# A change to a kernel

A Trainium2 kernel in raw Bass. Each change is traced through the code before it is run; then its result is given, and at the end why.

## The inputs

The reference program's inputs, by name, type and shape:

~~~text
x: float32 [32, 128, 128]
cond_1024: float32 [32, 128]
L0_cond_Wx: float32 [128, 512]
L0_cond_Wh: float32 [128, 512]
L0_cond_b: float32 [512]
L0_ffn_norm_weight: float32 [128]
L0_ffn_router_w: float32 [8, 128]
L0_ffn_sw1: float32 [128, 512]
L0_ffn_sb1: float32 [512]
L0_ffn_sw2: float32 [512, 128]
L0_ffn_sb2: float32 [128]
L0_ffn_ew1: float32 [8, 128, 512]
L0_ffn_eb1: float32 [8, 512]
L0_ffn_ew2: float32 [8, 512, 128]
L0_ffn_eb2: float32 [8, 128]
~~~

## The kernel

This version passes the check below. Parts that the changes do not touch are left out, as marked.

~~~python
import concourse.bass as bass
from concourse import mybir
from contextlib import ExitStack
F32 = mybir.dt.float32
F32R = mybir.dt.float32r
I32 = mybir.dt.int32
BF16 = mybir.dt.bfloat16
F16 = mybir.dt.float16
ALU = mybir.AluOpType
ACT = mybir.ActivationFunctionType
AX = mybir.AxisListType
N = 32
T = 128
D = 128
HID = 512
E = 8
X = E + 1
KT = HID // 128
GATES = 4
GS = 128 // N
STEPS = 16
TOK = STEPS * N
NG = STEPS // GS
CHUNKS = T // STEPS
TILES = X * KT
LEAD = 4
LAG = 3
ZB = 3
WRING = 5
RING = 6
H_SCALE = 2.0 ** 12
WH_SCALE = 2.0 ** 14
WH_LEAST = 2.0 ** -40
EPS_RMS = 1e-8
EPS_TOP = 1e-6
ROW_B1 = 0
ROW_B2 = ROW_B1 + TILES
ROW_NW = ROW_B2 + X
ROW_RW = ROW_NW + 1
ROWS = ROW_RW + E
def wait(eng, sem, value):
    if not isinstance(value, int) or value > 0:
        eng.wait_ge(sem, value)
class Segment:
    def __init__(self, ffn, lstm, base, start=LEAD, lead=LEAD, last=False, has_final=True):
        self.ffn, self.lstm, self.base = ffn, lstm, base
        self.first, self.last, self.tail = ffn is None, last, lstm is None
        self.has_final = has_final
        self.start, self.end = start, STEPS + lead
        self.before = STEPS + start
# ... lines 51 to 57 left out
        for l in self.steps:
# ... lines 59 to 66 left out
            if l == start + 1 and ffn is not None:
                self.spare.append("comb")
    def tiles_at(self, l):
        if self.ffn is None or l < self.start:
            return range(0)
        n = self.end - self.start
        return range(TILES * (l - self.start) // n, TILES * (l - self.start + 1) // n)
    def first_layer(self, l):
        return list(range(LAG if l == self.start and self.ffn is not None else 0)) + [
            j + LAG for j in self.tiles_at(l) if j + LAG < TILES]
    def held_back(self, l):
        return [j for j in self.first_layer(l)[-1:] if j < TILES - 1]
    def beside(self, l):
        return self.held_back(l - 1) + ([1] if self.opening(l) else [])
    def taken_on(self, l):
        return [j for j in self.first_layer(l) if j not in self.held_back(l) and not (self.opening(l) and j < 2)]
    def opening(self, l):
        return [0] if l == self.start and self.ffn is not None else []
    def weighed_at(self, l):
        return [j // KT - 1 for j in self.tiles_at(l) if j >= KT and j % KT == 1]
    def has_step(self, l):
        return not self.tail and not (self.last and l >= STEPS)
    def transposes_x(self, l):
        return not self.tail and not self.last and l == STEPS - GS
    def primes(self, l):
        k = l // GS + 1
        if self.tail or (self.last and k >= NG) or l % GS not in (1, 2):
            return None
        return k, range(0, 2) if l % GS == 1 else range(2, GATES)
    def use(self, name):
        return self.base + self.spare.index(name)
    def step(self, l):
        return self.lstm * STEPS + l
def adaln_ffn_kernel(nc, x, cond, Wx, Wh, b, nw, rw, sw1, sb1, sw2, sb2, ew1, eb1, ew2, eb2, out):
    ctx = ExitStack()
    with ctx:
        def sb(name, shape, dt=F32):
            return ctx.enter_context(nc.sbuf_tensor(name, shape, dt))
        def ps(name):
            return ctx.enter_context(nc.psum_tensor(name, [128, 512], F32))
        def sem(name):
            return ctx.enter_context(nc.semaphore(name))
        x_chunk = sb("x_chunk", [128, GS, D])
        x_t = sb("x_t", [D, TOK])
# ... lines 111 to 142 left out
        before = sb("before", [128, E, E])
# ... lines 144 to 151 left out
        comb = sb("comb", [128, E, NG])
        comb_rows = sb("comb_rows", [E * NG, 128])
# ... lines 154 to 162 left out
        weighted = [sb(f"weighted{s}", [128, TOK]) for s in range(2)]
        acc = sb("acc", [128, TOK])
        summed = sb("summed", [128, TOK])
# ... lines 166 to 168 left out
        spare_ps = ps("spare_ps")
# ... lines 170 to 186 left out
        s_spare = sem("spare_written")
        s_spare_read = sem("spare_read")
# ... lines 189 to 197 left out
        s_h = sem("h_done")
# ... lines 199 to 202 left out
        s_hi = sem("h_hi_done")
        s_lo = sem("h_lo_done")
        s_l2 = sem("h_used")
        s_wt = sem("weighted_done")
        s_acc = sem("acc_done")
# ... lines 208 to 216 left out
        s_xlo = sem("xn_lo_done")
# ... lines 218 to 221 left out
        ROUTE = 7
        UNITS = 8
        UNIT_WH, UNIT_WH_HALF, UNIT_WX, UNIT_WX_HALF, UNIT_TANH = range(5)
        BIAS_STEPS = 3
        WH_STEPS = 3
        PARAM_STEPS = 7
        block = ctx.enter_context(nc.Block())
        FIRST_LEAD = 2
        intro = Segment(None, 0, 0, start=0, lead=FIRST_LEAD, has_final=False)
# ... lines 231 to 233 left out
        LOOP_END = CHUNKS - 2
        def looped(i):
            return Segment(i, i + 1, (i - 1) * loop_uses + loop_base)
        late = Segment(CHUNKS - 2, CHUNKS - 1, loop_base + (LOOP_END - 1) * loop_uses, last=True)
        outro = Segment(CHUNKS - 1, None, late.base + len(late.spare))
        FINAL_USE = outro.base + len(outro.spare)
        def run(eng, segment):
            segment(intro)
            segment(early)
            with eng.Fori(1, LOOP_END) as i:
                segment(looped(i))
            segment(late)
            segment(outro)
        comb_dram = nc.dram_tensor("comb_scratch", (CHUNKS, E * TOK), F32, kind="Internal").ap()
        def by_step(tile):
            return tile[:, :].rearrange("p (g t n) -> p g t n", g=NG, t=GS)
        def by_group(tile):
            return tile[:, :].rearrange("p (t n g) -> p g t n", t=GS, n=N)
# ... lines 252 to 254 left out
        def _(sp):
            def load_x(c):
                sp.dma_start(x_chunk[:, :, :].rearrange("p t d -> p (t d)"), x_by_chunk[c]).then_inc(s_x, 16)
            def load_residual(c):
                sp.dma_start(x_res[:, :, :].rearrange("p t d -> p (t d)"), x_by_chunk[c]).then_inc(s_res, 16)
            def store(c):
                sp.dma_start(out_by_chunk[c], out_sb[:, :, :].rearrange("p t d -> p (t d)")).then_inc(s_out, 16)
            rows = [(ROW_B1, sb1.rearrange("(j p) -> j p", p=128)), (ROW_B1 + KT, eb1.rearrange("e (j p) -> (e j) p", p=128)),
                    (ROW_B2, sb2.rearrange("(a p) -> a p", a=1)), (ROW_B2 + 1, eb2),
                    (ROW_NW, nw.rearrange("(a p) -> a p", a=1)), (ROW_RW, rw)]
            load_x(0)
            sp.dma_start(h0_in[:, :], cond).then_inc(s_h0, 16)
            for r, src in rows:
                sp.dma_start(params_in[r:r + src.shape[0], :], src).then_inc(s_params_in, 16)
            def load_expert(n):
                w1, w2 = (sw1, sw2) if n == 0 else (ew1[n - 1], ew2[n - 1])
                sp.dma_start(w_raw[n % WRING][:, 0, :], w1).then_inc(s_w[n], 16)
                sp.dma_start(w_raw[n % WRING][:, 1, :].rearrange("p (j o) -> p j o", j=KT),
                             w2.rearrange("(j p) o -> p j o", p=128)).then_inc(s_w[n], 16)
            for n in range(WRING):
                load_expert(n)
            def segment(g):
                if not g.tail and not g.last:
                    sp.wait_ge(s_spare, g.use("x_first") + 1 if g.first else g.base)
                    load_x(g.lstm + 1)
                for l in g.steps:
                    if l == g.start + 1 and g.ffn is not None:
                        sp.wait_ge(s_spare_read, g.use("comb") + 1)
                        sp.dma_start(comb_dram[g.ffn].rearrange("(r t) -> r t", t=128), comb_rows[:, :]).then_inc(s_row, 16)
                        sp.wait_ge(s_row, (g.ffn + 1) * 16)
                        for half in range(2):
                            wait(sp, s_wt, g.ffn * X - (0 if half else E // 2))
                            sp.dma_start(comb_bc[:, half * E // 2:(half + 1) * E // 2, :].rearrange("p e t -> p (e t)"),
                                         comb_dram[g.ffn, half * E // 2 * TOK:(half + 1) * E // 2 * TOK].partition_broadcast(128)
                                         ).then_inc(s_bc[half], 16)
                    if l == g.start + 2 and g.ffn is not None:
                        if g.has_final:
                            sp.wait_ge(s_spare_read, g.use("final") + 1)
                            store(g.ffn - 1)
                        load_residual(g.ffn)
                    n = WRING + l // 2 - 1
                    if g.first and l % 2 == 0 and WRING <= n < X:
                        sp.wait_ge(s_w_split, 2 * (n - WRING + 1))
                        load_expert(n)
            run(sp, segment)
            sp.wait_ge(s_spare_read, FINAL_USE + 1)
            store(CHUNKS - 1)
            sp.wait_ge(s_out, 16 * CHUNKS)
        @block.gpsimd
        def _(pool):
            count = [0]
            def ordered(ins):
                count[0] += 1
                ins.then_inc(s_const_step, 1)
                pool.wait_ge(s_const_step, count[0])
            nc.gpsimd.memset(b_rows[:, :], 0.0).then_inc(s_zeroed, 1)
            ordered(nc.gpsimd.memset(ident[:, :], 0.0))
            nc.gpsimd.affine_select(out=ident[:, :], in_=ident[:, :], compare_op=ALU.not_equal, fill=1.0, base=0,
                                    pattern=[[-1, 128]], channel_multiplier=1).then_inc(s_consts, 1)
            ordered(nc.gpsimd.memset(gate_mask[:, :, :], 0.0))
            ordered(nc.gpsimd.memset(b_scale[:, :], 0.5))
            for r in (0, 32):
                ordered(nc.gpsimd.affine_select(out=gate_mask[:, :, :], in_=gate_mask[:, :, :], compare_op=ALU.not_equal,
                                                fill=1.0, base=-r, pattern=[[-1, GATES], [0, 128]], channel_multiplier=1))
                ordered(nc.gpsimd.affine_select(out=b_scale[:, :], in_=b_scale[:, :], compare_op=ALU.not_equal,
                                                fill=1.0, base=-(r + GATES - 1), pattern=[[0, 1]], channel_multiplier=1))
            ordered(nc.gpsimd.memset(gates[0][:, GATES, :], 0.0))
            nc.gpsimd.memset(ones[:, :], 1.0).then_inc(s_consts, 1)
            ordered(nc.gpsimd.memset(before[:, :, :], 1.0))
            ordered(nc.gpsimd.affine_select(out=before[:, :, :], in_=before[:, :, :], compare_op=ALU.is_gt,
                                            fill=0.0, base=0, pattern=[[1, E], [-1, E]], channel_multiplier=0))
            nc.gpsimd.memset(minus_half[:, :], -0.5).then_inc(s_consts, 1)
            pool.wait_ge(s_consts, 3)
            def segment(g):
                for l in g.steps:
                    if l == g.take_stats_at:
                        pool.wait_ge(s_var, g.lstm + 1)
                        nc.gpsimd.tensor_tensor(rms[:, :], var[:, :], minus_half[:, :], ALU.pow).then_inc(s_rms, 1)
                        pool.wait_ge(s_rms, g.lstm + 1)
                        pool.wait_ge(s_raw, g.lstm + 1)
                        nc.gpsimd.tensor_tensor(logits[:, :, :], raw_logits[:, :, :],
                                                rms[:, :].unsqueeze(2).broadcast_to([128, NG, E]), ALU.mult).then_inc(s_logits, 1)
                    if l == g.start and g.has_final:
                        c = g.ffn - 1
                        pool.wait_ge(s_wt, (c + 1) * X)
                        pool.wait_ge(s_acc, (c + 1) * E - 1)
                        pool.wait_ge(s_spare, g.base)
                        nc.gpsimd.tensor_tensor(by_group(summed), by_step(acc), by_step(weighted[(X - 1) % 2]), ALU.add).then_inc(s_acc, 1)
                    for n in g.weighed_at(l):
                        if n > 0:
                            pool.wait_ge(s_wt, g.ffn * X + n + 1)
                            wait(pool, s_acc, g.ffn * E + n - 1)
                            nc.gpsimd.tensor_tensor(acc[:, :], acc[:, :], weighted[n % 2][:, :], ALU.add).then_inc(s_acc, 1)
                    if l == g.take_scale_at:
                        pool.wait_ge(s_route, g.lstm * ROUTE + 2)
                        nc.gpsimd.tensor_tensor(equal[:, :, :, :], equal[:, :, :, :],
                                                before[:, :, :].unsqueeze(1).broadcast_to([128, NG, E, E]), ALU.mult).then_inc(s_masked, 1)
                        pool.wait_ge(s_masked, g.lstm * 2 + 1)
                        nc.gpsimd.tensor_tensor(above[:, :, :, :], above[:, :, :, :], equal[:, :, :, :], ALU.add).then_inc(s_masked, 1)
            run(pool, segment)
        @block.scalar
        def _(act):
            act.dma_start(wh_raw[:, :], Wh).then_inc(s_wh_in, 16)
            act.dma_start(wx_raw[:, :], Wx).then_inc(s_wx_in, 16)
            act.wait_ge(s_zeroed, 1)
            for r in (0, 32):
                act.dma_start(b_rows[r:r + GATES, :], b.rearrange("(g p) -> g p", p=128)).then_inc(s_brow, 16)
            act.wait_ge(s_consts, 2)
            nc.scalar.copy(gate_maskr[:, :, :], gate_mask[:, :, :]).then_inc(s_mask, 1)
            act.wait_ge(s_wx_in, 16)
            act.wait_ge(s_unit, UNITS)
            S = (GATES - 1) * D
            nc.scalar.mul(wx[:, 0:S], wx_raw[:, 0:S], unit[:, UNIT_WX_HALF:UNIT_WX_HALF + 1])
            nc.scalar.mul(wx[:, S:], wx_raw[:, S:], unit[:, UNIT_WX:UNIT_WX + 1]).then_inc(s_wx, 1)
            def squares(g, k):
                act.wait_ge(s_hs, g.step(GS * (k + 1)))
                if k == 0 and not g.first:
                    act.wait_ge(s_copied, g.lstm)
                cols = slice(k * 128, (k + 1) * 128)
                nc.scalar.activation(h_sq[:, cols], hs[:, cols], ACT.Square).then_inc(s_sq, 1)
            def relu(g, j):
                J = g.ffn * TILES + j
                act.wait_ge(s_z, J + 1)
                wait(act, s_l2, J - RING + 1)
                bias = params[:, ROW_B1 + j:ROW_B1 + j + 1]
                if j % 2 == 0:
                    nc.scalar.activation(h_hi[j % RING][:, :], z_ps[j % ZB][:, :], ACT.Relu, bias=bias)
                nc.scalar.activation(h_full[j % RING][:, :], z_ps[j % ZB][:, :], ACT.Relu, bias=bias).then_inc(s_hf, 1)
            def segment(g):
                for l in g.steps:
                    for j in g.opening(l):
                        relu(g, j)
                    if g.has_step(l):
                        s = g.step(l)
                        act.wait_ge(s_gates, s + 1)
                        nc.scalar.activation(gates[l % 2][:, 0:GATES, :],
                                             gate_ps[(l // GS) % 2][:, :].rearrange("p (g t n) -> p g t n", g=GATES, n=N)[:, :, l % GS, :],
                                             ACT.Tanh, scale=unit[:, UNIT_TANH:UNIT_TANH + 1]).then_inc(s_gates_act, 1)
                    if not g.tail and l % GS == 0 and GS <= l <= STEPS:
                        squares(g, l // GS - 1)
                    for j in g.beside(l):
                        relu(g, j)
                    if g.has_step(l):
                        act.wait_ge(s_c, s + 1)
                        nc.scalar.activation(tanh_c[:, :], gates[(l + 1) % 2][:, GATES, :], ACT.Tanh, scale=0.5).then_inc(s_tanh_c, 1)
                    if g.first and l < 2 * X:
                        n, w = l // 2, l % 2
                        act.wait_ge(s_w[n], 32)
                        nc.scalar.copy(w_hi[:, n, w, :], w_raw[n % WRING][:, w, :]).then_inc(s_w_hi, 1)
                    for j in g.taken_on(l):
                        relu(g, j)
                    if l == g.scale_at:
                        act.wait_ge(s_logits, g.lstm + 1)
                        nc.scalar.activation(probs[:, :, :], logits[:, :, :], ACT.Sigmoid).then_inc(s_probs, 1)
            run(act, segment)
        @block.vector
        def _(dve):
            def evacuate_x():
                nc.vector.tensor_copy(by_step(x_t), by_group(spare_ps)).then_inc(s_spare_read, 1)
            def chain(sem):
                n = [0]
                def step(ins):
                    n[0] += 1
                    ins.then_inc(sem, 1)
                    dve.wait_ge(sem, n[0])
                    return n[0]
                return step
            S = (GATES - 1) * D
            dve.wait_ge(s_wh_in, 16)
            nc.vector.tensor_reduce(row_max[:, :], wh_raw[:, :], AX.X, ALU.max, apply_absolute_value=True).then_inc(s_row_max, 1)
            dve.wait_ge(s_spare, intro.use("wh_max") + 1)
            nc.vector.tensor_reduce(wh_max[:, :], spare_ps[:, 0:128], AX.X, ALU.max).then_inc(s_spare_read, 1)
            dve.wait_ge(s_spare_read, intro.use("wh_max") + 1)
            scale = chain(s_unit)
            scale(nc.vector.tensor_scalar(row_max[:, :], wh_max[:, :], WH_LEAST, None, ALU.max))
            scale(nc.vector.tensor_scalar(wh_top[:, :].bitcast(I32), row_max[:, :].bitcast(I32), 0x7F800000, None, ALU.bitwise_and))
            scale(nc.vector.reciprocal(wh_top_inv[:, :], wh_top[:, :]))
            for column, factor in ((UNIT_WH, WH_SCALE), (UNIT_WH_HALF, WH_SCALE / 2), (UNIT_WX, WH_SCALE * H_SCALE),
                                   (UNIT_WX_HALF, WH_SCALE * H_SCALE / 2)):
                nc.vector.tensor_scalar(unit[:, column:column + 1], wh_top_inv[:, :], factor, None, ALU.mult).then_inc(s_unit, 1)
            nc.vector.tensor_scalar(unit[:, UNIT_TANH:UNIT_TANH + 1], wh_top[:, :], 1.0 / (WH_SCALE * H_SCALE), None, ALU.mult).then_inc(s_unit, 1)
            dve.wait_ge(s_unit, UNITS)
            bias_step, param_step = chain(s_setup), chain(s_params)
# ... lines 438 to 440 left out
            bias_step(nc.vector.tensor_copy(b_round[:, :], b_scaled[:, :]))
            nc.vector.tensor_copy(b_parts[0:32, :], b_scaled[0:32, :])
            bias_step(nc.vector.tensor_tensor(b_parts[32:64, :], b_scaled[32:64, :], b_round[32:64, :].bitcast(F32), ALU.subtract))
            wh_step = chain(s_wh)
            nc.vector.tensor_scalar(wh[:, 0:S], wh_raw[:, 0:S], unit[:, UNIT_WH_HALF:UNIT_WH_HALF + 1], None, ALU.mult)
            wh_step(nc.vector.tensor_scalar(wh[:, S:], wh_raw[:, S:], unit[:, UNIT_WH:UNIT_WH + 1], None, ALU.mult))
            dve.wait_ge(s_spare, intro.use("x_first") + 1)
            evacuate_x()
            dve.wait_ge(s_spare, intro.use("h0") + 1)
            nc.vector.tensor_scalar(h_init[:, :], spare_ps[:, 0:N], H_SCALE, None, ALU.mult).then_inc(s_spare_read, 1)
            wh_step(nc.vector.tensor_copy(wh_parts[:, 0, :], wh[:, :]))
            nc.vector.tensor_tensor(wh_parts[:, 1, :], wh[:, :], wh_parts[:, 0, :], ALU.subtract).then_inc(s_wh, 1)
            def prepare_params(l):
                if l == 1:
                    dve.wait_ge(s_spare, intro.use("params") + 1)
                    nc.vector.tensor_copy(params[:, :], spare_ps[:, 0:ROWS]).then_inc(s_spare_read, 1)
                    dve.wait_ge(s_spare_read, intro.use("params") + 1)
                    param_step(nc.vector.tensor_scalar(nw_scaled[:, :], params[:, ROW_NW:ROW_NW + 1], 1.0 / H_SCALE, None, ALU.mult))
                if l == 2:
# ... lines 460 to 462 left out
                    param_step(nc.vector.tensor_tensor(rw_rest[:, 0, :], rw_scaled[:, :], rw_parts[:, 0, :], ALU.subtract))
                    param_step(nc.vector.tensor_copy(rw_parts[:, 1, :], rw_rest[:, 0, :]))
                if l == 4:
                    param_step(nc.vector.tensor_tensor(rw_rest[:, 1, :], rw_rest[:, 0, :], rw_parts[:, 1, :], ALU.subtract))
                    last = param_step(nc.vector.tensor_copy(rw_parts[:, 2, :], rw_rest[:, 1, :]))
                    assert last == PARAM_STEPS
            def split(g, j):
                J = g.ffn * TILES + j
                dve.wait_ge(s_hf, J + 1)
                if j % 2:
                    nc.vector.tensor_copy(h_hi[j % RING][:, :], h_full[j % RING][:, :]).then_inc(s_hi, 1)
                    dve.wait_ge(s_hi, g.ffn * (TILES // 2) + j // 2 + 1)
                nc.vector.tensor_tensor(h_lo[j % RING][:, :], h_full[j % RING][:, :],
                                        h_hi[j % RING][:, :].bitcast(F32), ALU.subtract).then_inc(s_lo, 1)
            def weigh(c, n):
                dve.wait_ge(s_l2, c * TILES + (n + 1) * KT)
                b2 = params[:, ROW_B2 + n:ROW_B2 + n + 1]
                if n == 0:
                    nc.vector.tensor_scalar(acc[:, :], eo_ps[0][:, :], b2, None, ALU.add).then_inc(s_wt, 1)
                else:
                    dve.wait_ge(s_bc[(n - 1) // (E // 2)], (c + 1) * 16)
                    wait(dve, s_acc, c * E + n - 2)
                    nc.vector.scalar_tensor_tensor(weighted[n % 2][:, :], eo_ps[n % 2][:, :], b2, comb_bc[:, n - 1, :],
                                                   ALU.add, ALU.mult).then_inc(s_wt, 1)
            def final(ffn, use):
                dve.wait_ge(s_spare, use + 1)
                dve.wait_ge(s_res, 16 * (ffn + 1))
                wait(dve, s_out, 16 * ffn)
                nc.vector.tensor_tensor(out_sb[:, :, :], spare_ps[:, :].rearrange("p (t d) -> p t d", t=GS),
                                        x_res[:, :, :], ALU.add).then_inc(s_spare_read, 1)
            def split_xn(g):
                c = g.lstm
                dve.wait_ge(s_spare_read, g.use("scale") + 1)
                wait(dve, s_z, c * TILES)
                nc.vector.tensor_copy(xn_hi[:, :], xn[:, :]).then_inc(s_xhi, 1)
                dve.wait_ge(s_xhi, c + 1)
                nc.vector.tensor_tensor(xn_lo[:, :], xn[:, :], xn_hi[:, :].bitcast(F32), ALU.subtract).then_inc(s_xlo, 1)
            def compare(c):
                dve.wait_ge(s_probs, c + 1)
                other = probs[:, :, :].unsqueeze(2).broadcast_to([128, NG, E, E])
                own = probs[:, :, :].unsqueeze(3).broadcast_to([128, NG, E, E])
                nc.vector.tensor_tensor(above[:, :, :, :], other, own, ALU.is_gt).then_inc(s_route, 1)
                nc.vector.tensor_tensor(equal[:, :, :, :], other, own, ALU.is_equal).then_inc(s_route, 1)
            def choose(c):
                n = [2]
                def ordered(ins):
                    n[0] += 1
                    ins.then_inc(s_route, 1)
                    dve.wait_ge(s_route, c * ROUTE + n[0])
                dve.wait_ge(s_masked, (c + 1) * 2)
                ordered(nc.vector.tensor_reduce(rank[:, :, :], above[:, :, :, :], AX.X, ALU.add))
                ordered(nc.vector.scalar_tensor_tensor(chosen[:, :, :], rank[:, :, :], 1.5, probs[:, :, :], ALU.is_lt, ALU.mult))
                ordered(nc.vector.tensor_reduce(total[:, :], chosen[:, :, :], AX.X, ALU.add))
                ordered(nc.vector.tensor_scalar(total_inv[:, :], total[:, :], EPS_TOP, None, ALU.add))
                ordered(nc.vector.reciprocal(total[:, :], total_inv[:, :]))
                nc.vector.tensor_tensor(comb[:, :, :].rearrange("p e g -> p g e"), chosen[:, :, :],
                                        total[:, :].unsqueeze(2).broadcast_to([128, NG, E]), ALU.mult).then_inc(s_comb, 1)
                assert n[0] == ROUTE
            def take_spare(g, l):
                if l == g.take_stats_at:
                    dve.wait_ge(s_spare, g.use("stats") + 1)
                    nc.vector.tensor_copy(stats[:, :, :], spare_ps[:, 0:NG * (1 + 3 * E)].rearrange("p (g k) -> p g k", g=NG)).then_inc(s_spare_read, 1)
                    dve.wait_ge(s_spare_read, g.use("stats") + 1)
                    nc.vector.tensor_scalar(var[:, :], stats[:, :, 0], 1.0 / (D * H_SCALE * H_SCALE), EPS_RMS, ALU.mult, ALU.add).then_inc(s_var, 1)
                    nc.vector.tensor_reduce(raw_logits[:, :, :], stats[:, :, 1:].rearrange("p g (k e) -> p g e k", k=3),
                                            AX.X, ALU.add).then_inc(s_raw, 1)
                if l == g.take_scale_at:
                    dve.wait_ge(s_spare, g.use("scale") + 1)
                    nc.vector.scalar_tensor_tensor(xn[:, :], hs[:, 0:TOK], nw_scaled[:, 0:1], spare_ps[:, :], ALU.mult, ALU.mult).then_inc(s_spare_read, 1)
            def segment(g):
                for l in g.steps:
                    if not g.first:
                        take_spare(g, l)
                    if l == g.start and g.has_final:
                        weigh(g.ffn - 1, X - 1)
                    for j in g.opening(l):
                        split(g, j)
                    if g.has_step(l):
                        s, now, nxt = g.step(l), gates[l % 2], gates[(l + 1) % 2]
                        dve.wait_ge(s_gates_act, s + 1)
                        wait(dve, s_c, s)
                        nc.vector.scalar_tensor_tensor(uv[:, :, :], now[:, 0:2, :], 1.0, now[:, 3:5, :], ALU.add, ALU.mult).then_inc(s_uv, 1)
                        dve.wait_ge(s_uv, s + 1)
                        nc.vector.scalar_tensor_tensor(nxt[:, GATES, :], uv[:, 1, :], 0.5, uv[:, 0, :], ALU.mult, ALU.add).then_inc(s_c, 1)
                        nc.vector.tensor_scalar(o_scaled[:, :], now[:, 2, :], 1.0, H_SCALE / 2, ALU.add, ALU.mult).then_inc(s_o, 1)
                    for j in g.beside(l):
                        split(g, j)
                    if g.has_step(l):
                        dve.wait_ge(s_tanh_c, s + 1)
                        dve.wait_ge(s_o, s + 1)
                        cols = slice(l * N, (l + 1) * N)
                        nc.vector.tensor_tensor(h_a[:, cols], o_scaled[:, :], tanh_c[:, :], ALU.mult).then_inc(s_ha, 1)
                        nc.vector.tensor_tensor(hs[:, cols], o_scaled[:, :], tanh_c[:, :], ALU.mult).then_inc(s_hs, 1)
                        dve.wait_ge(s_hs, s + 1)
                        nc.vector.tensor_tensor(h_b[:, cols], hs[:, cols], h_a[:, cols], ALU.subtract).then_inc(s_h, 1)
                    if g.transposes_x(l):
                        dve.wait_ge(s_spare, g.use("x_next") + 1)
                        evacuate_x()
                    if g.first:
                        take_spare(g, l)
                    if l == g.start + 2 and g.has_final:
                        final(g.ffn - 1, g.use("final"))
                    if g.first:
                        prepare_params(l)
                    if g.first and l < 2 * X:
                        n, w = l // 2, l % 2
                        dve.wait_ge(s_w_hi, l + 1)
                        nc.vector.tensor_tensor(w_lo[:, n, w, :], w_raw[n % WRING][:, w, :], w_hi[:, n, w, :].bitcast(F32), ALU.subtract).then_inc(s_w_split, 1)
                    for j in g.taken_on(l):
                        split(g, j)
                    if l == g.take_scale_at:
                        split_xn(g)
                        compare(g.lstm)
                    if l == g.end - 1 and g.has_step(l):
                        lead = (g.end - STEPS) * N
                        dve.wait_ge(s_h, g.step(l) + 1)
                        for state in (h_a, h_b, hs):
                            last = nc.vector.tensor_copy(state[:, 0:lead], state[:, TOK:TOK + lead])
                        last.then_inc(s_copied, 1)
                    if l == g.start and g.ffn is not None:
                        choose(g.ffn)
                    if l == g.start + 1 and g.ffn is not None:
                        dve.wait_ge(s_spare, g.use("comb") + 1)
                        nc.vector.tensor_copy(comb_rows[:, :], spare_ps[0:E * NG, 0:128]).then_inc(s_spare_read, 1)
                    for n in g.weighed_at(l):
                        weigh(g.ffn, n)
            run(dve, segment)
            weigh(CHUNKS - 1, X - 1)
            dve.wait_ge(s_acc, CHUNKS * E - 1)
            dve.wait_ge(s_wt, CHUNKS * X)
            nc.vector.tensor_tensor(by_group(summed), by_step(acc), by_step(weighted[(X - 1) % 2]), ALU.add).then_inc(s_acc, 1)
            final(CHUNKS - 1, FINAL_USE)
        @block.tensor
        def _(pe):
            def to_spare(g_use):
                wait(pe, s_spare_read, g_use)
            def transpose_x(c, use):
                pe.wait_ge(s_x, 16 * (c + 1))
                to_spare(use)
                for t in range(GS):
                    last = nc.tensor.transpose(spare_ps[:, t * 128:(t + 1) * 128], x_chunk[:, t, :], ident[:, :])
                last.then_inc(s_spare, 1)
            def prime(group, which):
                bank = gate_ps[group % 2]
                if 0 in which:
                    nc.tensor.matmul(bank[:, :], b_parts[:, :], gate_maskr[:, :, :].rearrange("p g c -> p (g c)"), start=True,
                                     stop=False, skip_group_check=True)
                for k in which:
                    nc.tensor.matmul(bank[:, k * 128:(k + 1) * 128], wx[:, k * D:(k + 1) * D],
                                     x_t[:, (group % NG) * 128:(group % NG + 1) * 128], start=False, stop=False,
                                     skip_group_check=True)
            def lstm_step(g, l):
                s = g.step(l)
                bank = gate_ps[(l // GS) % 2]
                if g.first and l == 0:
                    pe.wait_ge(s_wh, 1)
                    wait(pe, s_spare_read, g.use("h0") + 1)
                    for k in range(GATES):
                        c0 = k * 128
                        last = nc.tensor.matmul(bank[:, c0:c0 + N], wh[:, k * D:(k + 1) * D], h_init[:, :], start=False, stop=False,
                                                skip_group_check=True)
                    last.then_inc(s_gates, 1)
                    return
                if g.first and l == 1:
                    pe.wait_ge(s_wh, WH_STEPS)
                prev = l - 1 if l > g.start else g.before - 1
                cols = slice(prev * N, (prev + 1) * N)
                wait(pe, s_ha, s)
                for h, parts in ((h_a, (0, 1)), (h_b, (0,))):
                    for k in range(GATES):
                        c0 = k * 128 + (l % GS) * N
                        for w in parts:
                            if h is h_b and k == 0 and w == 0:
                                wait(pe, s_h, s)
                            last = nc.tensor.matmul(bank[:, c0:c0 + N], wh_parts[:, w, k * D:(k + 1) * D], h[:, cols], start=False,
                                                    stop=(l % GS == GS - 1), skip_group_check=True)
                last.then_inc(s_gates, 1)
            def layer1(g, j):
                J = g.ffn * TILES + j
                n, k = j // KT, j % KT
                if j == 0:
                    pe.wait_ge(s_xlo, g.ffn + 1)
                wait(pe, s_hf, J - ZB + 1)
                if isinstance(g.ffn, int) and g.ffn == 0 and k == 0:
                    pe.wait_ge(s_w_split, 2 * n + 1)
                z, cols = z_ps[j % ZB][:, :], slice(k * 128, (k + 1) * 128)
                nc.tensor.matmul(z, w_hi[:, n, 0, cols], xn_hi[:, :], start=True, stop=False)
                nc.tensor.matmul(z, w_lo[:, n, 0, cols], xn_hi[:, :], start=False, stop=False)
                nc.tensor.matmul(z, w_hi[:, n, 0, cols], xn_lo[:, :], start=False, stop=True).then_inc(s_z, 1)
            def layer2(g, j):
                J = g.ffn * TILES + j
                n, k = j // KT, j % KT
                pe.wait_ge(s_lo, J + 1)
                if k == 0:
                    wait(pe, s_wt, g.ffn * X + (n - 1 if n else 0))
                if isinstance(g.ffn, int) and g.ffn == 0 and k == 0:
                    pe.wait_ge(s_w_split, 2 * n + 2)
                eo, cols = eo_ps[n % 2][:, :], slice(k * 128, (k + 1) * 128)
                nc.tensor.matmul(eo, w_hi[:, n, 1, cols], h_hi[j % RING][:, :], start=(k == 0), stop=False)
                nc.tensor.matmul(eo, w_lo[:, n, 1, cols], h_hi[j % RING][:, :], start=False, stop=False)
                nc.tensor.matmul(eo, w_hi[:, n, 1, cols], h_lo[j % RING][:, :], start=False, stop=(k == KT - 1)).then_inc(s_l2, 1)
            def broadcast_columns(src):
                for k in range(NG):
                    last = nc.tensor.transpose(spare_ps[:, k * 128:(k + 1) * 128], src(k).broadcast_to([128, 128]), ident[:, :])
                last.then_inc(s_spare, 1)
            def final(ffn, use):
                pe.wait_ge(s_acc, E * (ffn + 1))
                to_spare(use)
                for k in range(GS):
                    last = nc.tensor.transpose(spare_ps[:, k * 128:(k + 1) * 128], summed[:, k * 128:(k + 1) * 128], ident[:, :])
                last.then_inc(s_spare, 1)
            def segment(g):
                if g.first:
                    pe.wait_ge(s_consts, 1)
                    pe.wait_ge(s_row_max, 1)
                    nc.tensor.transpose(spare_ps[:, 0:128], row_max[:, 0:1].broadcast_to([128, 128]), ident[:, :]).then_inc(s_spare, 1)
                    transpose_x(0, g.use("x_first"))
                    pe.wait_ge(s_h0, 16)
                    to_spare(g.use("h0"))
                    nc.tensor.transpose(spare_ps[:, 0:N], h0_in[:, :], ident[0:N, 0:N]).then_inc(s_spare, 1)
                    pe.wait_ge(s_mask, 1)
                    pe.wait_ge(s_wx, 1)
                    pe.wait_ge(s_setup, BIAS_STEPS)
                    wait(pe, s_spare_read, g.use("x_first") + 1)
                    prime(0, range(GATES))
                for l in g.steps:
                    if g.ffn is not None and l == g.start:
                        for j in range(LAG):
                            layer1(g, j)
                    if g.has_step(l):
                        lstm_step(g, l)
                    if g.first and l == 0:
                        pe.wait_ge(s_params_in, 6 * 16)
                        to_spare(g.use("params"))
                        nc.tensor.transpose(spare_ps[:, 0:ROWS], params_in[:, :], ident[0:ROWS, 0:ROWS]).then_inc(s_spare, 1)
                    if g.transposes_x(l):
                        transpose_x(g.lstm + 1, g.use("x_next"))
                    if g.primes(l):
                        if l == STEPS - GS + 1:
                            wait(pe, s_spare_read, g.use("x_next") + 1)
                        prime(*g.primes(l))
                    if l == g.start + 2 and g.has_final:
                        final(g.ffn - 1, g.use("final"))
                    for j in g.tiles_at(l):
                        if j + LAG < TILES:
                            layer1(g, j + LAG)
                        layer2(g, j)
                    if l == g.start + 1 and g.ffn is not None:
                        pe.wait_ge(s_comb, g.ffn + 1)
                        to_spare(g.use("comb"))
                        nc.tensor.transpose(spare_ps[0:E * NG, 0:128], comb[:, :, :].rearrange("p e g -> p (e g)"), ident[:, :]).then_inc(s_spare, 1)
                    if l == g.stats_at:
                        pe.wait_ge(s_sq, NG * (g.lstm + 1))
                        if g.first:
                            pe.wait_ge(s_params, PARAM_STEPS)
                        to_spare(g.use("stats"))
                        for q in range(NG):
                            cols, c0 = slice(q * 128, (q + 1) * 128), q * (1 + 3 * E)
                            nc.tensor.matmul(spare_ps[:, c0:c0 + 1], h_sq[:, cols], ones[:, :], start=True, stop=True)
                            parts = rw_parts[:, :, :].rearrange("p k e -> p (k e)")
                            nc.tensor.matmul(spare_ps[:, c0 + 1:c0 + 1 + 3 * E], h_a[:, cols], parts, start=True, stop=False)
                            last = nc.tensor.matmul(spare_ps[:, c0 + 1:c0 + 1 + 3 * E], h_b[:, cols], parts, start=False, stop=True)
                        last.then_inc(s_spare, 1)
                    if l == g.scale_at:
                        pe.wait_ge(s_rms, g.lstm + 1)
                        to_spare(g.use("scale"))
                        broadcast_columns(lambda k: rms[:, k:k + 1])
            run(pe, segment)
            final(CHUNKS - 1, FINAL_USE)
_INS = ['x', 'cond_1024', 'L0_cond_Wx', 'L0_cond_Wh', 'L0_cond_b', 'L0_ffn_norm_weight', 'L0_ffn_router_w', 'L0_ffn_sw1',
        'L0_ffn_sb1', 'L0_ffn_sw2', 'L0_ffn_sb2', 'L0_ffn_ew1', 'L0_ffn_eb1', 'L0_ffn_ew2', 'L0_ffn_eb2']
_OUTS = [((N, T, D), 'float32')]
def kernel(**inputs):
    import numpy as _np
# ... lines 737 to 741 left out
    for name in _INS:
        a = _np.ascontiguousarray(inputs[name])
        arrays[f"in_{name}_dram"] = a
        args.append(nc.dram_tensor(f"in_{name}_dram", a.shape, _mybir.dt.from_np(a.dtype), kind="ExternalInput").ap())
    for i, (shape, dtype) in enumerate(_OUTS):
        dt = _mybir.dt.from_np(_np.dtype(dtype))
        args.append(nc.dram_tensor(f"out_{i}_dram", shape, dt, kind="ExternalOutput").ap())
# ... lines 749 to 752 left out
~~~

## The check

Each version is built for the chip and then run in the instruction-level simulator with its race detector on. The run must end, and the outputs must be finite and agree with the reference within bounds. A version can fail by a data race, a semaphore race, a deadlock, NaN or inf, wrong values, a read of memory that it has not written, or a refusal by the build. The simulator fills memory that was never written with NaN and refuses most reads of bytes that still belong to an earlier tile.

## Change 1, to the kernel above

~~~diff
--- before.py
+++ after.py
@@ -26,6 +26,7 @@
 LEAD = 4
 LAG = 3
 ZB = 3
+OPEN = LAG + 1
 WRING = 5
 RING = 6
 H_SCALE = 2.0 ** 12
@@ -72,18 +73,18 @@
         n = self.end - self.start
         return range(TILES * (l - self.start) // n, TILES * (l - self.start + 1) // n)
     def first_layer(self, l):
-        return list(range(LAG if l == self.start and self.ffn is not None else 0)) + [
-            j + LAG for j in self.tiles_at(l) if j + LAG < TILES]
+        return [j + LAG for j in self.tiles_at(l) if OPEN <= j + LAG < TILES]
     def held_back(self, l):
         return [j for j in self.first_layer(l)[-1:] if j < TILES - 1]
     def beside(self, l):
-        return self.held_back(l - 1) + ([1] if self.opening(l) else [])
+        return self.held_back(l - 1) + ([2] if self.ffn is not None and l == self.start else [])
     def taken_on(self, l):
-        return [j for j in self.first_layer(l) if j not in self.held_back(l) and not (self.opening(l) and j < 2)]
-    def opening(self, l):
-        return [0] if l == self.start and self.ffn is not None else []
+        opened = range(3, OPEN) if self.ffn is not None and l == self.start else []
+        return [*opened, *(j for j in self.first_layer(l) if j not in self.held_back(l))]
     def weighed_at(self, l):
-        return [j // KT - 1 for j in self.tiles_at(l) if j >= KT and j % KT == 1]
+        return [j // KT - 1 for j in self.tiles_at(l) if j >= KT and j % KT == 0]
+    def opens(self, l):
+        return not self.tail and l == self.end - 1
     def has_step(self, l):
         return not self.tail and not (self.last and l >= STEPS)
     def transposes_x(self, l):
@@ -334,17 +335,17 @@
                         pool.wait_ge(s_raw, g.lstm + 1)
                         nc.gpsimd.tensor_tensor(logits[:, :, :], raw_logits[:, :, :],
                                                 rms[:, :].unsqueeze(2).broadcast_to([128, NG, E]), ALU.mult).then_inc(s_logits, 1)
-                    if l == g.start and g.has_final:
-                        c = g.ffn - 1
-                        pool.wait_ge(s_wt, (c + 1) * X)
-                        pool.wait_ge(s_acc, (c + 1) * E - 1)
-                        pool.wait_ge(s_spare, g.base)
-                        nc.gpsimd.tensor_tensor(by_group(summed), by_step(acc), by_step(weighted[(X - 1) % 2]), ALU.add).then_inc(s_acc, 1)
                     for n in g.weighed_at(l):
                         if n > 0:
                             pool.wait_ge(s_wt, g.ffn * X + n + 1)
                             wait(pool, s_acc, g.ffn * E + n - 1)
                             nc.gpsimd.tensor_tensor(acc[:, :], acc[:, :], weighted[n % 2][:, :], ALU.add).then_inc(s_acc, 1)
+                    if l == g.end - 1 and g.ffn is not None and not g.tail:
+                        pool.wait_ge(s_wt, (g.ffn + 1) * X)
+                        pool.wait_ge(s_acc, (g.ffn + 1) * E - 1)
+                        if g.has_final:
+                            pool.wait_ge(s_spare, g.use("final") + 1)
+                        nc.gpsimd.tensor_tensor(by_group(summed), by_step(acc), by_step(weighted[(X - 1) % 2]), ALU.add).then_inc(s_acc, 1)
                     if l == g.take_scale_at:
                         pool.wait_ge(s_route, g.lstm * ROUTE + 2)
                         nc.gpsimd.tensor_tensor(equal[:, :, :, :], equal[:, :, :, :],
@@ -366,14 +367,18 @@
             S = (GATES - 1) * D
             nc.scalar.mul(wx[:, 0:S], wx_raw[:, 0:S], unit[:, UNIT_WX_HALF:UNIT_WX_HALF + 1])
             nc.scalar.mul(wx[:, S:], wx_raw[:, S:], unit[:, UNIT_WX:UNIT_WX + 1]).then_inc(s_wx, 1)
+            def evacuate_x(use):
+                act.wait_ge(s_spare, use + 1)
+                nc.scalar.copy(by_step(x_t), by_group(spare_ps)).then_inc(s_spare_read, 1)
+            evacuate_x(intro.use("x_first"))
             def squares(g, k):
                 act.wait_ge(s_hs, g.step(GS * (k + 1)))
                 if k == 0 and not g.first:
                     act.wait_ge(s_copied, g.lstm)
                 cols = slice(k * 128, (k + 1) * 128)
                 nc.scalar.activation(h_sq[:, cols], hs[:, cols], ACT.Square).then_inc(s_sq, 1)
-            def relu(g, j):
-                J = g.ffn * TILES + j
+            def relu(c, j):
+                J = c * TILES + j
                 act.wait_ge(s_z, J + 1)
                 wait(act, s_l2, J - RING + 1)
                 bias = params[:, ROW_B1 + j:ROW_B1 + j + 1]
@@ -382,18 +387,18 @@
                 nc.scalar.activation(h_full[j % RING][:, :], z_ps[j % ZB][:, :], ACT.Relu, bias=bias).then_inc(s_hf, 1)
             def segment(g):
                 for l in g.steps:
-                    for j in g.opening(l):
-                        relu(g, j)
                     if g.has_step(l):
                         s = g.step(l)
                         act.wait_ge(s_gates, s + 1)
                         nc.scalar.activation(gates[l % 2][:, 0:GATES, :],
                                              gate_ps[(l // GS) % 2][:, :].rearrange("p (g t n) -> p g t n", g=GATES, n=N)[:, :, l % GS, :],
                                              ACT.Tanh, scale=unit[:, UNIT_TANH:UNIT_TANH + 1]).then_inc(s_gates_act, 1)
-                    if not g.tail and l % GS == 0 and GS <= l <= STEPS:
+                    if not g.tail and (l == STEPS or (l % GS == 2 and GS < l < STEPS)):
                         squares(g, l // GS - 1)
                     for j in g.beside(l):
-                        relu(g, j)
+                        relu(g.ffn, j)
+                    if g.opens(l) and not g.first:
+                        relu(g.lstm, 0)
                     if g.has_step(l):
                         act.wait_ge(s_c, s + 1)
                         nc.scalar.activation(tanh_c[:, :], gates[(l + 1) % 2][:, GATES, :], ACT.Tanh, scale=0.5).then_inc(s_tanh_c, 1)
@@ -401,16 +406,19 @@
                         n, w = l // 2, l % 2
                         act.wait_ge(s_w[n], 32)
                         nc.scalar.copy(w_hi[:, n, w, :], w_raw[n % WRING][:, w, :]).then_inc(s_w_hi, 1)
+                    if g.transposes_x(l):
+                        evacuate_x(g.use("x_next"))
                     for j in g.taken_on(l):
-                        relu(g, j)
+                        relu(g.ffn, j)
                     if l == g.scale_at:
                         act.wait_ge(s_logits, g.lstm + 1)
                         nc.scalar.activation(probs[:, :, :], logits[:, :, :], ACT.Sigmoid).then_inc(s_probs, 1)
+                    if g.opens(l):
+                        for j in range(0 if g.first else 1, 2):
+                            relu(g.lstm, j)
             run(act, segment)
         @block.vector
         def _(dve):
-            def evacuate_x():
-                nc.vector.tensor_copy(by_step(x_t), by_group(spare_ps)).then_inc(s_spare_read, 1)
             def chain(sem):
                 n = [0]
                 def step(ins):
@@ -444,8 +452,6 @@
             wh_step = chain(s_wh)
             nc.vector.tensor_scalar(wh[:, 0:S], wh_raw[:, 0:S], unit[:, UNIT_WH_HALF:UNIT_WH_HALF + 1], None, ALU.mult)
             wh_step(nc.vector.tensor_scalar(wh[:, S:], wh_raw[:, S:], unit[:, UNIT_WH:UNIT_WH + 1], None, ALU.mult))
-            dve.wait_ge(s_spare, intro.use("x_first") + 1)
-            evacuate_x()
             dve.wait_ge(s_spare, intro.use("h0") + 1)
             nc.vector.tensor_scalar(h_init[:, :], spare_ps[:, 0:N], H_SCALE, None, ALU.mult).then_inc(s_spare_read, 1)
             wh_step(nc.vector.tensor_copy(wh_parts[:, 0, :], wh[:, :]))
@@ -466,12 +472,12 @@
                     param_step(nc.vector.tensor_tensor(rw_rest[:, 1, :], rw_rest[:, 0, :], rw_parts[:, 1, :], ALU.subtract))
                     last = param_step(nc.vector.tensor_copy(rw_parts[:, 2, :], rw_rest[:, 1, :]))
                     assert last == PARAM_STEPS
-            def split(g, j):
-                J = g.ffn * TILES + j
+            def split(c, j):
+                J = c * TILES + j
                 dve.wait_ge(s_hf, J + 1)
                 if j % 2:
                     nc.vector.tensor_copy(h_hi[j % RING][:, :], h_full[j % RING][:, :]).then_inc(s_hi, 1)
-                    dve.wait_ge(s_hi, g.ffn * (TILES // 2) + j // 2 + 1)
+                    dve.wait_ge(s_hi, c * (TILES // 2) + j // 2 + 1)
                 nc.vector.tensor_tensor(h_lo[j % RING][:, :], h_full[j % RING][:, :],
                                         h_hi[j % RING][:, :].bitcast(F32), ALU.subtract).then_inc(s_lo, 1)
             def weigh(c, n):
@@ -533,10 +539,6 @@
                 for l in g.steps:
                     if not g.first:
                         take_spare(g, l)
-                    if l == g.start and g.has_final:
-                        weigh(g.ffn - 1, X - 1)
-                    for j in g.opening(l):
-                        split(g, j)
                     if g.has_step(l):
                         s, now, nxt = g.step(l), gates[l % 2], gates[(l + 1) % 2]
                         dve.wait_ge(s_gates_act, s + 1)
@@ -546,7 +548,11 @@
                         nc.vector.scalar_tensor_tensor(nxt[:, GATES, :], uv[:, 1, :], 0.5, uv[:, 0, :], ALU.mult, ALU.add).then_inc(s_c, 1)
                         nc.vector.tensor_scalar(o_scaled[:, :], now[:, 2, :], 1.0, H_SCALE / 2, ALU.add, ALU.mult).then_inc(s_o, 1)
                     for j in g.beside(l):
-                        split(g, j)
+                        split(g.ffn, j)
+                    if l == g.end - 1 and g.ffn is not None:
+                        weigh(g.ffn, X - 1)
+                    if g.opens(l) and not g.first:
+                        split(g.lstm, 0)
                     if g.has_step(l):
                         dve.wait_ge(s_tanh_c, s + 1)
                         dve.wait_ge(s_o, s + 1)
@@ -555,9 +561,6 @@
                         nc.vector.tensor_tensor(hs[:, cols], o_scaled[:, :], tanh_c[:, :], ALU.mult).then_inc(s_hs, 1)
                         dve.wait_ge(s_hs, s + 1)
                         nc.vector.tensor_tensor(h_b[:, cols], hs[:, cols], h_a[:, cols], ALU.subtract).then_inc(s_h, 1)
-                    if g.transposes_x(l):
-                        dve.wait_ge(s_spare, g.use("x_next") + 1)
-                        evacuate_x()
                     if g.first:
                         take_spare(g, l)
                     if l == g.start + 2 and g.has_final:
@@ -568,26 +571,27 @@
                         n, w = l // 2, l % 2
                         dve.wait_ge(s_w_hi, l + 1)
                         nc.vector.tensor_tensor(w_lo[:, n, w, :], w_raw[n % WRING][:, w, :], w_hi[:, n, w, :].bitcast(F32), ALU.subtract).then_inc(s_w_split, 1)
+                    if l == g.start + 1 and g.ffn is not None:
+                        dve.wait_ge(s_spare, g.use("comb") + 1)
+                        nc.vector.tensor_copy(comb_rows[:, :], spare_ps[0:E * NG, 0:128]).then_inc(s_spare_read, 1)
                     for j in g.taken_on(l):
-                        split(g, j)
+                        split(g.ffn, j)
                     if l == g.take_scale_at:
                         split_xn(g)
                         compare(g.lstm)
-                    if l == g.end - 1 and g.has_step(l):
-                        lead = (g.end - STEPS) * N
-                        dve.wait_ge(s_h, g.step(l) + 1)
+                    if l == g.start and not g.first and not g.tail:
+                        dve.wait_ge(s_h, g.step(l))
                         for state in (h_a, h_b, hs):
-                            last = nc.vector.tensor_copy(state[:, 0:lead], state[:, TOK:TOK + lead])
+                            last = nc.vector.tensor_copy(state[:, 0:g.start * N], state[:, TOK:TOK + g.start * N])
                         last.then_inc(s_copied, 1)
                     if l == g.start and g.ffn is not None:
                         choose(g.ffn)
-                    if l == g.start + 1 and g.ffn is not None:
-                        dve.wait_ge(s_spare, g.use("comb") + 1)
-                        nc.vector.tensor_copy(comb_rows[:, :], spare_ps[0:E * NG, 0:128]).then_inc(s_spare_read, 1)
                     for n in g.weighed_at(l):
                         weigh(g.ffn, n)
+                    if g.opens(l):
+                        for j in range(0 if g.first else 1, 2):
+                            split(g.lstm, j)
             run(dve, segment)
-            weigh(CHUNKS - 1, X - 1)
             dve.wait_ge(s_acc, CHUNKS * E - 1)
             dve.wait_ge(s_wt, CHUNKS * X)
             nc.vector.tensor_tensor(by_group(summed), by_step(acc), by_step(weighted[(X - 1) % 2]), ALU.add).then_inc(s_acc, 1)
@@ -637,13 +641,13 @@
                             last = nc.tensor.matmul(bank[:, c0:c0 + N], wh_parts[:, w, k * D:(k + 1) * D], h[:, cols], start=False,
                                                     stop=(l % GS == GS - 1), skip_group_check=True)
                 last.then_inc(s_gates, 1)
-            def layer1(g, j):
-                J = g.ffn * TILES + j
+            def layer1(c, j):
+                J = c * TILES + j
                 n, k = j // KT, j % KT
                 if j == 0:
-                    pe.wait_ge(s_xlo, g.ffn + 1)
+                    pe.wait_ge(s_xlo, c + 1)
                 wait(pe, s_hf, J - ZB + 1)
-                if isinstance(g.ffn, int) and g.ffn == 0 and k == 0:
+                if isinstance(c, int) and c == 0 and k == 0:
                     pe.wait_ge(s_w_split, 2 * n + 1)
                 z, cols = z_ps[j % ZB][:, :], slice(k * 128, (k + 1) * 128)
                 nc.tensor.matmul(z, w_hi[:, n, 0, cols], xn_hi[:, :], start=True, stop=False)
@@ -686,9 +690,6 @@
                     wait(pe, s_spare_read, g.use("x_first") + 1)
                     prime(0, range(GATES))
                 for l in g.steps:
-                    if g.ffn is not None and l == g.start:
-                        for j in range(LAG):
-                            layer1(g, j)
                     if g.has_step(l):
                         lstm_step(g, l)
                     if g.first and l == 0:
@@ -704,8 +705,8 @@
                     if l == g.start + 2 and g.has_final:
                         final(g.ffn - 1, g.use("final"))
                     for j in g.tiles_at(l):
-                        if j + LAG < TILES:
-                            layer1(g, j + LAG)
+                        if OPEN <= j + LAG < TILES:
+                            layer1(g.ffn, j + LAG)
                         layer2(g, j)
                     if l == g.start + 1 and g.ffn is not None:
                         pe.wait_ge(s_comb, g.ffn + 1)
@@ -727,6 +728,9 @@
                         pe.wait_ge(s_rms, g.lstm + 1)
                         to_spare(g.use("scale"))
                         broadcast_columns(lambda k: rms[:, k:k + 1])
+                    if g.opens(l):
+                        for j in range(OPEN):
+                            layer1(g.lstm, j)
             run(pe, segment)
             final(CHUNKS - 1, FINAL_USE)
 _INS = ['x', 'cond_1024', 'L0_cond_Wx', 'L0_cond_Wh', 'L0_cond_b', 'L0_ffn_norm_weight', 'L0_ffn_router_w', 'L0_ffn_sw1',
~~~

### Trace

1. The diff, in order.
   - `OPEN = 4` is added.
   - `first_layer` drops tiles below OPEN; `beside`, `taken_on` and `weighed_at` change; `opening` goes and `opens` (l == end-1, not tail) comes.
   - Pool: the `summed` add moves from the next start to end-1 (acc, weighted[0], s_acc).
   - ACT: `evacuate_x` moves here (spare_ps, x_t, s_spare_read). Squares 0..2 move to l = 6, 10, 14. Relus 0 and 1 of chunk g.lstm move to end-1.
   - DVE: evacuation removed; splits 0 and 1 and weigh(X-1) move to end-1; the comb_rows copy comes before `taken_on`; the state copy moves to l == start.
   - PE: layer1 tiles 0..3 move to end-1.
   - `__init__` is partly left out: the values of stats_at, take_stats_at, scale_at and take_scale_at are not printed.

2. Tile order. With start 4 and end 20, tiles_at(4) = 0,1, tiles_at(5) = 2,3, tiles_at(6) = 4,5, tiles_at(18) = 31,32 and tiles_at(19) = 33,34,35. Layer 1 issues 0..3 at l=19, 4 at l=4, 5,6 at l=5, and 34,35 at l=18. ACT and DVE take 0,1 at l=19, 2 beside l=4, 3 in `taken_on(4)`, 4 held to l=5, then 5. Nothing is skipped or repeated, so s_z, s_hf and s_lo still count in tile order. At l=19 `first_layer` is empty and held_back(18) is empty because 35 is not below 35. The early segment presumably starts at 2 (its construction is left out); 18 steps of two tiles give the same pattern.

3. Do rings collide at the opening? For J = 36c, layer1 waits s_hf >= 36c-2, so old tile 33, the last user of z_ps[0], has been read. Tiles 1 and 2 wait 36c-1 and 36c. Tile 3 reuses z_ps[0] and waits s_hf >= 36c+1, which is relu 0. Relu 0 waits s_l2 >= 36c-5, so tile 30 has left h_hi[0], h_lo[0] and h_full[0]. Those waits cover every slot.

4. Can end-1 deadlock? For a non-first segment ACT holds `relu(g.lstm, 0)` before tanh_c, and DVE holds weigh(8) and split 0 there. Weigh(8) needs s_l2 = 36(c+1). PE issues lstm_step(19), then layer2 33..35, whose s_lo values came from splits done by l=18. Relu 0 needs layer1(0), which needs s_xlo = lstm+1 from `split_xn` at take_scale_at. Were take_scale_at equal to 19, a cycle would form: split_xn stands behind DVE's wait on s_tanh_c. The lines setting it are left out. The printed shape has non-first segments take the spare at the top of a step and first ones after their h write, and `not g.first` guards exactly these early openings; no printed line places it at 19. The intro, of two lead steps, opens after split_xn, compare and probs, so layer1(3) -> relu 0 -> split 0 resolves.

5. Accumulation. `weighed_at` with j%4 == 0 gives n=0 at j=4 and n=7 at j=32. `weigh` waits s_l2 for (n+1)*4 tiles, already issued before that j. Layer2(8) waits s_wt >= X*c+1, met by weigh(0) at l=6; tile 8 comes at l=7. Weigh(8) waits s_acc >= cE+6, the add that reads weighted[0] as n=6. Layer2(0) of the next chunk waits s_wt >= X*ffn, so eo_ps[0] is free.

6. Does weigh(0), which has no s_acc wait, overwrite acc while Pool still reads it for `summed`? It is now at j=4, still in step start+2. DVE runs `final` earlier in that step, waiting on s_spare; PE's `final` waited s_acc >= E*(ffn+1). That orders it. Weighted[0] is next written at n=2 behind s_acc >= cE.

7. `summed` itself: Pool writes it at end-1 after `s_spare >= g.use("final") + 1`, thus after the previous transposes read it. Without has_final there is no earlier reader. Its inputs have s_wt = 9(c+1) and s_acc = 8(c+1)-1. In the tail Pool skips it, and DVE's closing add has weigh(8) from the outro's end-1, followed by both waits.

8. x_t on ACT. ScalarE may read PSUM and write SBUF; the copy keeps one partition dim and three free dims in fp32. Prior prime matmuls on x_t precede the x transposes on PE, and the Trainium skill's TensorE page states that matmuls complete in program order. ACT waits s_spare after those transposes. Prime at l=13 waits s_spare_read of x_next. Is s_spare_read now ambiguous, with two engines incrementing? Each use after wh_max first has `to_spare(use)`, and each reader waits s_spare >= use+1: wh_max gives 1, ACT's x_first 2, DVE's h0 3. A later reader cannot start before the earlier increment, so the count remains ordered.

9. Setup cycle: ACT evacuates after s_unit = 8, which DVE reaches before its h0 wait. PE's transpose_x needs only the x load (s_x) and wh_max read. DVE's h0 wait then depends on ACT's evacuation, which depends on nothing later from DVE. It resolves. At l=12 ACT's evacuation needs PE's lstm_step(12) and transposes, neither needing later relus.

10. State copy. Previous steps end at count lstm*16+start, exactly `g.step(l)` at start, so the s_h wait covers sources 16..19 (16,17 for early). Destinations 0..start-1 were read by the previous stats and by xn: PE's stats reached DVE through s_spare, which also covers the squares through s_sq, and DVE passed s_spare_read for xn. lstm_step(start) reads column before-1 = 19, a source, not a destination. The sources are rewritten only from step 16 on.

11. Squares: k = 0,1,2,3 at l = 6,10,14,16, four per chunk as `NG * (g.lstm + 1)` requires. k=0 waits s_copied >= lstm; early, loop and late each add one, so chunk 1 needs 1 and gets it at its own start. In early, columns 2,3 are covered by s_hs >= step(4). Late has no steps after 15, but its l=16 square waits only for 16 steps.

12. comb_rows before `taken_on` at start+1: PE reaches the comb transpose after layer1 5,6 and layer2 2,3. These need relus up to 3 and splits up to 3, all from l=start. `choose` ran in the step before. No cycle.

13. Params are now read by ACT in the intro. DVE wrote them at l=1; relu waits s_z, PE waited s_xlo, and DVE increments that after its s_spare_read wait for params. Weights: layer1(0, 0) waits s_w_split >= 1, written at l=0.

14. Weighing: the riskiest access is relu and split 0 placed ahead of tanh_c at end-1. It is closed by `pe.wait_ge(s_xlo, c + 1)` being met by split_xn in an earlier step, which rests on the unprinted take_scale_at. The other moved accesses are each ordered by a printed wait. The forecast is a pass, with deadlock the main residual risk.

Verdict before the run: it passes the check (chance of passing: 85 in 100).

### Result

The version passed the check.

## Why change 1 passed

A near version failed with a data race:

~~~text
RaceCondition: Single-core race (core 0)
WRITE(weighted1) without proper synchronization with prior op READ(weighted1) which is Pool instruction #46, but this WRITE is only synchronized with Pool instructions through #43.
Prior Instruction I-328 :  PL TensorTensor wait:S[acc_done]>=R[Pool_tmp_325] out=[dt.float32@acc_set:[[512, 128], [1, 512]]] in=[dt.float32@acc_set:[[512, 128], [1, 512]], dt.float32@weighted1_set:[[512, 128], [1, 512]]] op=AluOpType.add  update:S[acc_done]++1
[cut]
~~~

From that version to this one:

~~~diff
--- before.py
+++ after.py
@@ -83,5 +83,5 @@
         return [*opened, *(j for j in self.first_layer(l) if j not in self.held_back(l))]
     def weighed_at(self, l):
-        return [j // KT - 1 for j in self.tiles_at(l) if j >= KT and j % KT == 1]
+        return [j // KT - 1 for j in self.tiles_at(l) if j >= KT and j % KT == 0]
     def opens(self, l):
         return not self.tail and l == self.end - 1
~~~

The tight spot is the order of `weigh(7)` and `weigh(8)` on DVE. The change adds `weigh(g.ffn, X - 1)` at `l == g.end - 1`, ahead of the step's `weighed_at` loop. For the 16-step segments (start 4, end 20), tiles_at(18) is 31, 32 and tiles_at(19) is 33, 34, 35. With `j % KT == 0`, n = 7 falls on tile 32 in l = 18, so `weigh(7)` is issued first.

In the near version, `j % KT == 1` put n = 7 on tile 33, in l = 19 itself. DVE then issued `weigh(8)` before `weigh(7)`. Of s_wt, Pool's add for n = 7 waits only for the count `g.ffn * X + n + 1`, that is 9c + 8, which the increment of `weigh(8)` met. Pool could read `weighted1` before `weigh(7)` wrote it. `weigh(7)` waits only for s_acc 8c + 5, which does not cover the same chunk's add for n = 7; the 8c + 6 that `weigh(8)` waited for before it does not cover it either. The message names a Pool add reading `weighted1` and a later unsynchronized write; that write is likely `weigh(7)`.

The deciding rule comes from the code: s_wt counts in issue order, so weights must be issued in the order of n. The old kernel tolerated `== 1` because `weigh(g.ffn - 1, X - 1)` stood at the next segment's start.

On a chip. No chip run of this version is shown, and a pass in the simulator leaves that open.

The trace in hindsight. The forecast was right. Steps 2 and 5 held the needed numbers, tile 32 in l = 18 and n = 7 at j = 32, but no step compared that with `weigh(8)` at l = 19, and step 14 named another access as riskiest.

Step 12 is false: "relus up to 3 and splits up to 3, all from l=start". Tiles 0 and 1 are taken at the previous segment's end-1; only 2 and 3 come from l = start. The absence of a cycle still holds.

Step 4 rested on the unprinted take_scale_at, and step 2 presumed the start of early. The pass settles the deadlock doubt for this build in the simulator.

To carry over. When the last item of a counted series moves to an earlier step, compute the step and the place on the queue where the item before it is issued, since a reader that waits only for a count can be released by the wrong one.
